# A change to a kernel

A Trainium2 kernel in Tile for eight cores. Each change is traced through the code before it is run; then its result is given, and at the end why.

## The inputs

From the reference program:

~~~python
kernel_name = 'mk_seq_postln_d2_jaxref_r8_812db2'
~~~

The reference program's inputs, by name, type and shape, before any split over the cores:

~~~text
L0_attn_x: bfloat16 [4, 512, 512]
L0_attn_wq: bfloat16 [512, 4096]
L0_attn_wk: bfloat16 [512, 1024]
L0_attn_wv: bfloat16 [512, 1024]
L0_attn_wo: bfloat16 [4096, 512]
L0_ffn_w12: bfloat16 [1024, 512]
L0_ffn_b12: bfloat16 [1024]
L0_ffn_w3: bfloat16 [512, 512]
L0_ffn_b3: bfloat16 [512]
L1_attn_w_attn: bfloat16 [512, 1536]
L1_attn_b_attn: bfloat16 [1536]
L1_attn_w_proj: bfloat16 [512, 512]
L1_attn_b_proj: bfloat16 [512]
L1_ffn_w12: bfloat16 [1024, 512]
L1_ffn_b12: bfloat16 [1024]
L1_ffn_w3: bfloat16 [512, 512]
L1_ffn_b3: bfloat16 [512]
~~~

## The kernel

This version passes the check below.

~~~python
import math
import ml_dtypes
import numpy as np
import concourse.bass as bass
import concourse.tile as tile
from concourse import mybir
from concourse.libnrt import (
    TRN2_NUM_CORES_PER_NODE,
    PhysicalAddress,
    get_dma_mask_from_physical,
    logical_to_physical_core_id,
)
BF = mybir.dt.bfloat16
F32 = mybir.dt.float32
ACTF = mybir.ActivationFunctionType
OP = mybir.AluOpType
PE, ACT, DVE, POOL, SP = (
    mybir.EngineType.PE,
    mybir.EngineType.Activation,
    mybir.EngineType.DVE,
    mybir.EngineType.Pool,
    mybir.EngineType.SP,
)
EPS = 1e-5
C8 = ("core_a", "core_b", "hbm")
def input_shard_spec():
    spec = {"L0_attn_x": (("core_a", "core_b"), None, None), "L0_attn_wo": ("hbm", None)}
    for n in "qkv":
        spec[f"L0_attn_w{n}"] = (None, "hbm")
    for l in range(2):
        spec[f"L{l}_ffn_w12"] = (C8, None)
        spec[f"L{l}_ffn_w3"] = (C8, None)
    return spec
def _consts():
    half = 64
    inv = 10000.0 ** (-np.arange(half, dtype=np.float64) / half)
    pos = np.arange(512, dtype=np.float64)
    ang = pos[None, :] * inv[:, None]
    cos = np.tile(np.cos(ang), (2, 1))
    sin = np.tile(np.sin(ang), (2, 1))
    i = np.arange(128)
    low = (i[:, None] <= i[None, :]).astype(np.float64)
    upp = (i[:, None] > i[None, :]).astype(np.float64)
    slopes = (2.0 ** (-0.25)) ** np.arange(1, 33, dtype=np.float64)
    def wtab(delta):
        return np.exp(slopes[None, :] * (i[:, None] + delta - 64.0))
    bf, fp = [], []
    off = {}
    for par in range(2):
        sg = np.concatenate([sin[:64], -sin[64:]], 0)
        parts = [
            ("ident", np.eye(128)), ("cos", cos), ("sin", sg),
            ("low", low), ("upp", upp),
            ("w0", wtab(0)), ("w3", wtab(-384 if par == 0 else -128)),
            ("w4", wtab(-256)), ("w5F", wtab(-128) * par), ("w5L", wtab(-128) * (1 - par)),
        ]
        o = 0
        for n, a in parts:
            off[n] = (o, a.shape[1])
            o += a.shape[1]
        bf.append(np.concatenate([a for _, a in parts], 1))
        vm = np.zeros((128, 4))
        for v in range(4):
            vm[:, v] = ((i % 64) // 16 == v) / 16.0
        fparts = [("vm", vm), ("sa", np.full((128, 1), 1.0 - par)), ("sb", np.full((128, 1), float(par))),
                  ("mhalf", np.full((128, 1), -0.5))]
        o = 0
        for n, a in fparts:
            off[n] = (o, a.shape[1])
            o += a.shape[1]
        fp.append(np.concatenate([a for _, a in fparts], 1))
    ex = []
    for par in range(2):
        blocks = (0, 1, 2, 3) if par == 0 else (1, 0, None, 2)
        tabs = []
        for qb in ((0, 3) if par == 0 else (1, 2)):
            for kb in blocks:
                rel = (i[None, :] - i[:, None] + ((kb or 0) - qb) * 128).astype(np.float64)
                tabs.append(np.where((rel <= 0) & (kb is not None), rel, -1e30))
        tabs.append(np.tile(slopes[None, :], (128, 1)))
        tabs.append((i[:, None] // 16 == np.arange(8)[None, :]).astype(np.float64))
        ex.append(np.concatenate(tabs, 1))
    off["ex"] = np.stack(ex).astype(np.float32)
    return (np.stack(bf).astype(np.float32).astype(ml_dtypes.bfloat16),
            np.stack(fp).astype(np.float32), off)
def kernel(tc: tile.TileContext, ins: dict, outs: list) -> None:
    nc = tc.nc
    out = outs[0]
    cbf, cfp, off = _consts()
    cbf_d = nc.inline_tensor(cbf, name="cbf")
    cfp_d = nc.inline_tensor(cfp, name="cfp")
    NB, NF = cbf.shape[2], cfp.shape[2]
    cex_d = nc.inline_tensor(off["ex"], name="cex")
    pid = nc.partition_id()
    par = pid % 2
    from contextlib import ExitStack
    with ExitStack() as ctx:
        sb = ctx.enter_context(tc.tile_pool(name="sb", bufs=1))
        wk2 = ctx.enter_context(tc.tile_pool(name="wk2", bufs=2))
        class Banks:
            def __init__(self, *pools):
                self.pools, self.n = list(pools), 0
            def tile(self, shape, dtype, name="b"):
                self.n += 1
                return self.pools[self.n % len(self.pools)].tile(shape, dtype, name=name)
        pso = Banks(ctx.enter_context(tc.tile_pool(name="pso", bufs=1, space=bass.MemoryType.PSUM)))
        class Turns:
            def __init__(self, pool, **banks):
                self.pool, self.banks, self.n = pool, banks, {}
            def tile(self, shape, dtype, name):
                n = self.n[name] = (self.n.get(name, -1) + 1) % self.banks[name]
                return self.pool.tile(shape, dtype, name=f"{name}{n}")
        ps_cm = tc.tile_pool(name="ps", bufs=1, space=bass.MemoryType.PSUM)
        ps = Turns(ps_cm.__enter__(), pj=2, s=2, po=3)
        l0w = ctx.enter_context(tc.tile_pool(name="l0w", bufs=1))
        l0_cm = tc.tile_pool(name="l0", bufs=1)
        l0 = Turns(l0_cm.__enter__(), rq=2, ru=2, rw_=2, pt0_=3, pt1_=3, an=2)
        l0a_cm = tc.tile_pool(name="l0a", bufs=1)
        l0a = l0a_cm.__enter__()
        x = ins["L0_attn_x"]
        xs = l0a.tile([128, 4, 512], BF, name="xs")
        cb = sb.tile([128, NB], BF, name="cb")
        cf = sb.tile([128, NF], F32, name="cf")
        def cst(n):
            o, w = off[n]
            return (cf if n in ("vm", "sa", "sb", "mhalf") else cb)[:, o:o + w]
        c1 = off["cos"][0]
        junk = sb.tile([128, 512], BF, name="junk")
        nc.vector.memset(junk[:], 0.0)
        early = sb.tile([128, 1], F32, name="early")
        c2 = off["low"][0]
        wk = l0a.tile([128, 4, 512], BF, name="wk")
        wv = l0a.tile([128, 4, 512], BF, name="wv")
        wq = [l0a.tile([128, 4, 512], BF, name=f"wq{g}") for g in range(4)]
        wo = l0w.tile([128, 16, 512], BF, name="wo")
        nc.scalar.dma_start(out=cb[:, 0:c1], in_=cbf_d[0, :, 0:c1])
        nc.scalar.activation(early[:], junk[:, 0:1], ACTF.Exp)
        for j in range(2):
            nc.sync.dma_start(out=xs[:, 2 * j:2 * j + 2, :],
                                              in_=x[0, j * 256:(j + 1) * 256, :].rearrange("(a i) c -> i a c", a=2))
        def halves(dst, src, eng, i):
            eng.dma_start(out=dst[:, :, i * 256:(i + 1) * 256], in_=src[:, i * 256:(i + 1) * 256].rearrange("(k i) c -> i k c", i=128))
        halves(wk, ins["L0_attn_wk"], nc.sync, 0)
        halves(wq[0], ins["L0_attn_wq"], nc.sync, 0)
        nc.sync.dma_start(out=cb[:, c1:c2], in_=cbf_d[0, :, c1:c2])
        halves(wq[0], ins["L0_attn_wq"], nc.sync, 1)
        nc.sync.dma_start(out=wv[:], in_=ins["L0_attn_wv"].rearrange("(k i) c -> i k c", i=128))
        halves(wk, ins["L0_attn_wk"], nc.sync, 1)
        nc.sync.dma_start(out=cb[:, c2:NB], in_=cbf_d[bass.ds(par, 1), :, c2:NB].rearrange("a p n -> (a p) n"))
        nc.sync.dma_start(out=cf[:], in_=cfp_d[bass.ds(par, 1), :, :].rearrange("a p n -> (a p) n"))
        for g in range(1, 4):
            nc.sync.dma_start(out=wq[g][:], in_=ins["L0_attn_wq"][:, g * 512:(g + 1) * 512].rearrange("(k i) c -> i k c", i=128))
        xo = sb.tile([128, 2, 512], BF, name="xo")
        for i in range(2):
            nc.sync.dma_start(out=xo[:, i, :], in_=x[0, bass.ds((256 + par * 128) if i else 128 - par * 128, 128), :])
        ident = cst("ident")
        wn = l0a.tile([128, 2, 2, 512], BF, name="wn")
        for l in range(2):
            nc.sync.dma_start(out=wn[:, l, 0, :], in_=ins[f"L{l}_ffn_w12"][:, :])
            nc.sync.dma_start(out=wn[0:64, l, 1, :], in_=ins[f"L{l}_ffn_w3"][:, :])
        nc.sync.dma_start(out=wo[:], in_=ins["L0_attn_wo"].rearrange("(h d) c -> d h c", d=128))
        brow = sb.tile([128, 3, 512], BF, name="brow")
        nc.gpsimd.memset(brow[:], 0.0)
        bb = sb.tile([128, 3, 512], BF, name="bb")
        b2c = sb.tile([128, 2, 4], BF, name="b2c")
        b2f = sb.tile([128, 2, 4], F32, name="b2f")
        onesrow = sb.tile([128, 128], BF, name="onesrow")
        nc.gpsimd.memset(onesrow[:], 1.0)
        wap = sb.tile([128, 4, 2048], BF, name="wap")
        bqk = sb.tile([128, 4], BF, name="bqk")
        bqkf = sb.tile([128, 4], F32, name="bqkf")
        for l in range(2):
            nc.sync.dma_start(out=brow[0:1, l, :], in_=ins[f"L{l}_ffn_b12"][None, 0:512])
            nc.sync.dma_start(out=bb[:, 2 * l, :], in_=ins[f"L{l}_ffn_b3"][None, :].to_broadcast((128, 512)))
            with nc.allow_non_contiguous_dma(reason="bias columns"):
                nc.sync.dma_start(out=b2c[:, l, :], in_=ins[f"L{l}_ffn_b12"][512:1024].rearrange("(t i) -> i t", i=128))
        nc.sync.dma_start(out=wap[:, :, 0:1536], in_=ins["L1_attn_w_attn"].rearrange("(k i) c -> i k c", i=128))
        with nc.allow_non_contiguous_dma(reason="bias columns"):
            nc.sync.dma_start(out=bqk[:], in_=ins["L1_attn_b_attn"][0:512].rearrange("(t i) -> i t", i=128))
        nc.sync.dma_start(out=brow[0:1, 2, :], in_=ins["L1_attn_b_attn"][1024:1536][None, :])
        nc.sync.dma_start(out=bb[:, 1, :], in_=ins["L1_attn_b_proj"][None, :].to_broadcast((128, 512)))
        nc.sync.dma_start(out=wap[:, :, 1536:2048], in_=ins["L1_attn_w_proj"].rearrange("(k i) c -> i k c", i=128))
        nc.gpsimd.tensor_copy(bqkf[:], bqk[:])
        nc.gpsimd.tensor_copy(b2f[:], b2c[:])
        x1 = sb.tile([128, 2, 512], BF, name="x1")
        x2 = sb.tile([128, 2, 512], BF, name="x2")
        x3 = sb.tile([128, 2, 512], BF, name="x3")
        x4 = sb.tile([128, 2, 512], BF, name="x4")
        wsh = sb.tile([128, 2, 768], BF, name="wsh")
        wall = sb.tile([128, 8, 1536], BF, name="wall")
        def mm(o, a, b, start, stop, **kw):
            return nc.tensor.matmul(o, a, b, start=start, stop=stop, **kw)
        def ln_sums(psum, halves):
            st = wk2.tile([128, 2, 6], F32, name="lnst")
            n = 512 // halves
            for i in range(halves):
                nc.vector.bn_stats(st[:, i, :], psum[:, i * n:(i + 1) * n])
            return psum, st, halves
        def ln_stats(psum, halves=1, sums=None, neg=False):
            psum, st, halves = sums or ln_sums(psum, halves)
            mv = wk2.tile([128, 2], F32, name="lnmv")
            rs = wk2.tile([128, 1], F32, name="lnrs")
            nc.vector.bn_aggr(mv[:], st[:, 0:halves, :].rearrange("p a s -> p (a s)"))
            nc.vector.tensor_scalar(mv[:, 1:2], mv[:, 1:2], EPS, None, op0=OP.add)
            nc.gpsimd.tensor_tensor(rs[:], mv[:, 1:2], cst("mhalf"), op=OP.pow)
            if neg:
                nm = wk2.tile([128, 1], F32, name="lnnm")
                nc.vector.tensor_scalar(nm[:], mv[:, 0:1], -1.0, None, op0=OP.mult)
                return psum, nm, rs
            return psum, mv, rs
        def ln_apply(h, dst):
            psum, mv, rs = h
            nc.vector.tensor_scalar(dst, psum, mv[:, 0:1], rs[:], op0=OP.subtract, op1=OP.mult)
        def ln_apply_act(h, dst):
            psum, nm, rs = h
            sh = wk2.tile([128, 1], F32, name="lnsh")
            nc.gpsimd.tensor_tensor(sh[:], nm[:], rs[:], op=OP.mult)
            nc.scalar.activation(dst, psum, ACTF.Identity, scale=rs[:], bias=sh[:])
        def ok_count(oks, n, pool=None, name="o"):
            cnt = (pool or pso).tile([128, n], F32, name=name)
            for i, ok in enumerate(oks):
                mm(cnt[0:1, :], onesrow[:, 0:1], ok, i == 0, i == len(oks) - 1)
            return cnt, 128.0 * len(oks)
        def all_ok(count):
            cnt, full = count
            n = cnt.shape[1]
            each = wk2.tile([1, n], F32, name="each")
            total = wk2.tile([1, 1], F32, name="total")
            bad = wk2.tile([1, 1], mybir.dt.int32, name="bad")
            nc.scalar.activation(each[:], cnt[0:1, :], ACTF.Copy, accum_out=total[:])
            nc.scalar.activation(bad[:], total[:], ACTF.Copy, scale=-1.0, bias=full * n)
            return bad
        NODE = TRN2_NUM_CORES_PER_NODE
        def phys(node4):
            return [logical_to_physical_core_id(lg, node4, trn_type="TRN2") for lg in range(NODE)]
        same = phys(0) == phys(1)
        def arms(engines):
            for arm in tc.SwitchCoreId(engines, n=NODE if same else 4 * NODE):
                table = phys(arm.node_id_4 & 1)
                me = arm.pa.phys
                lg = table.index(me)
                yield lg % 8, me, table[lg - lg % 8:lg - lg % 8 + 8]
        def pair_exchange(pieces, outs_):
            with tc.collective(replica_groups=[list(range(8))], shared_outs=outs_, sems=1, alternate_barrier_sems=True) as cc:
                for r, me, chip in arms([POOL]):
                    to = chip[r ^ 1]
                    mask = get_dma_mask_from_physical(me, to)
                    assert bin(mask).count("1") == 16, hex(mask)
                    pa = PhysicalAddress.from_phys(to)
                    cc.remote_dma_fused([bass.RemoteDMATransfer(dma_engine_mask=mask, pieces=[
                        ([a], [bass.Dst(d, rid=pa.rid, pnc=pa.pnc, write_sem=cc.sems[0].sem)]) for a, d in pieces(r)])])
                cc.wait_inc(cc.sems[0], 16, acquire=outs_)
        part = sb.tile([128, 2, 512], BF, name="part")
        rx = sb.tile([128, 2, 512], BF, name="rx")
        xT = l0a.tile([128, 4, 512], BF, name="xT")
        def warm(dst, n, cols=512):
            for _ in range(n):
                mm(dst[:, 0:cols], junk[:, 0:128], junk[:, 0:cols], True, True)
        with tc.manual_schedule(engines={PE, ACT, DVE}):
            warm(pso.tile([128, 512], F32, name="o"), 6)
            for j in range(4):
                tp = ps.tile([128, 4, 128], BF, name="pj" if j % 2 == 0 else "s")
                for k in range(4):
                    nc.tensor.transpose(tp[:, k, :], xs[:, j, k * 128:(k + 1) * 128], ident)
                nc.vector.tensor_copy(xT[:, :, j * 128:(j + 1) * 128], tp[:])
        v1 = l0w.tile([128, 4, 4, 129], BF, name="v1")
        nc.gpsimd.memset(v1[:, :, :, 128], 1.0)
        at = l0w.tile([128, 4, 4, 4, 128], BF, name="at")
        kr = l0w.tile([128, 4, 512], BF, name="kr")
        qr = l0w.tile([128, 4, 4, 512], BF, name="qr")
        def rope(ps_, dst, pool):
            c, s = cst("cos"), cst("sin")
            qb_ = l0.tile([128, 512], BF, name="rq")
            u = l0.tile([128, 512], BF, name="ru")
            w = l0.tile([128, 512], BF, name="rw_")
            nc.scalar.copy(qb_[:], ps_)
            nc.vector.tensor_tensor(u[:], qb_[:], c, op=OP.mult)
            nc.vector.tensor_tensor(w[64:128], qb_[0:64], s[0:64], op=OP.mult)
            nc.vector.tensor_tensor(w[0:64], qb_[64:128], s[64:128], op=OP.mult)
            (nc.gpsimd if pool else nc.vector).tensor_tensor(dst, u[:], w[:], op=OP.add)
        def proj_k(g):
            pk = ps.tile([128, 512], F32, name="pj")
            n = 256 if g == 0 else 512
            for i in range(0, 512, n):
                for k in range(4):
                    mm(pk[:, i:i + n], wk[:, k, g * 128:(g + 1) * 128], xT[:, k, i:i + n], k == 0, k == 3)
            rope(pk[:], kr[:, g, :], g > 0)
        def proj_q(g, hi):
            pq = ps.tile([128, 512], F32, name="pj")
            for k in range(4):
                mm(pq[:], wq[g][:, k, hi * 128:(hi + 1) * 128], xT[:, k, :], k == 0, k == 3)
            rope(pq[:], qr[:, g, hi, :], hi < 3 if g == 0 else hi == 1)
        def proj_v(j):
            pvv = ps.tile([128, 512], F32, name="pj")
            for k in range(4):
                mm(pvv[:], xT[:, k, j * 128:(j + 1) * 128], wv[:, k, :], k == 0, k == 3)
            nc.scalar.copy(v1[:, j, :, 0:128], pvv[:].rearrange("i (v d) -> i v d", v=4))
        def share(l):
            tp = ps.tile([128, 768], BF, name="pj")
            for k in range(4):
                nc.tensor.transpose(tp[:, k * 128:(k + 1) * 128], wn[:, l, 0, k * 128:(k + 1) * 128], ident)
            for k in range(4):
                nc.tensor.transpose(tp[:, 512 + k * 64:512 + (k + 1) * 64], wn[0:64, l, 1, k * 128:(k + 1) * 128], ident[0:64, 0:64])
            nc.vector.tensor_copy(wsh[:, l, 0:512], tp[:, 0:512])
            nc.vector.tensor_scalar(wsh[:, l, 512:768], tp[:, 512:768], 0.5, None, op0=OP.mult)
        def gather_ffn():
            with tc.collective(replica_groups=[list(range(8))], shared_outs=[wall[:]], sems=1, alternate_barrier_sems=True) as cc:
                inc = cc.remote_dma_broadcast_einops(wall[:], wsh[:].rearrange("p l c -> p (l c)"),
                                                     remote_sem=cc.sems[0], repeat="R p f -> S p R f")
                cc.wait_inc(cc.sems[0], inc, acquire=[wall[:]])
        ptd, and_ = {}, {}
        rcs = sb.tile([128, 4, 4, 4], F32, name="rcs")
        def scores(g, b):
            for i, j in enumerate([b] if b == 0 else [b, b - 1]):
                s = ps.tile([128, 4, 128], F32, name="s")
                mm(s[:], kr[:, g, j * 128:(j + 1) * 128], qr[:, g, :, b * 128:(b + 1) * 128], True, True)
                pt = l0.tile([128, 4, 128], BF, name=f"pt{i}_")
                nc.scalar.activation(pt[:], s[:], ACTF.Exp, scale=128.0 ** -0.5)
                nc.gpsimd.affine_select(pt[:], pt[:], pattern=[[0, 4], [-1 if i else 1, 128]],
                                        compare_op=OP.is_gt if i else OP.is_ge, fill=0.0, base=0,
                                        channel_multiplier=1 if i else -1)
                ptd[g, b, j] = pt
        def pv(g, b):
            keys = [b] if b == 0 else [b, b - 1]
            an = and_[g, b] = l0.tile([128, 4, 128], BF, name="an")
            for gp in range(2):
                po = ps.tile([128, 2, 129], F32, name="po")
                for gi in range(2):
                    for i, j in enumerate(keys):
                        mm(po[:, gi, :], ptd[g, b, j][:, gp * 2 + gi, :], v1[:, j, g, :], i == 0, i == len(keys) - 1)
                rc = rcs[:, g, b, gp * 2:gp * 2 + 2]
                nc.vector.reciprocal(rc, po[:, :, 128])
                nc.vector.tensor_tensor(an[:, gp * 2:gp * 2 + 2, :], po[:, :, 0:128], rc[:, :, None].to_broadcast((128, 2, 128)), op=OP.mult)
        def att(g, b, last=False):
            tr = ps.tile([128, 4, 128], BF, name="po") if last else pso.tile([128, 4, 128], BF, name="o")
            for c in range(4):
                nc.tensor.transpose(tr[:, c, :], and_[g, b][:, c, :], ident)
            if last:
                nc.vector.tensor_copy(at[:, g, b, :, :], tr[:])
            else:
                nc.scalar.copy(at[:, g, b, :, :], tr[:])
        ORDER = (1, 0, 2, 3)
        mine = (par, 3 - par)
        theirs = (1 - par, 2 + par)
        acc = {}
        def wo_mm(own, i, lo, hi, name="pj", keep=False):
            if lo == 0:
                if not keep:
                    acc[bool(own), i] = (pso if name == "o" else ps).tile([128, 512], F32, name=name)
            blk = (mine if own else theirs)[i]
            for h in range(lo, hi):
                mm(acc[bool(own), i][:], at[:, h // 4, bass.ds(blk, 1), h % 4, :].rearrange("p a q -> p (a q)"), wo[:, h, :],
                   h == 0, h == 15 and not (own and i))
            if hi == 16 and not own:
                nc.vector.tensor_tensor(part[:, i, :], acc[bool(own), i][:], xo[:, i, :], op=OP.add)
        def l0_exact():
            with tc.tile_pool(name="fb", bufs=2) as fb:
                with tc.For_i(0, 4) as g, tc.For_i(0, 4) as h:
                    for b in range(4):
                        keys = [0] if b == 0 else [b - 1, b]
                        n = len(keys) * 128
                        s = ps.tile([128, 256], F32, name="s")
                        mm(s[:, 0:n], qr[:, bass.ds(g, 1), bass.ds(h, 1), b * 128:(b + 1) * 128].rearrange("p a c q -> p (a c q)"),
                           kr[:, bass.ds(g, 1), keys[0] * 128:keys[0] * 128 + n].rearrange("p a q -> p (a q)"), True, True)
                        sm = fb.tile([128, 256], F32, name="sm")
                        nc.vector.tensor_scalar(sm[:, 0:n], s[:, 0:n], 128.0 ** -0.5, None, op0=OP.mult)
                        if b:
                            nc.gpsimd.affine_select(sm[:, 0:128], sm[:, 0:128], pattern=[[1, 128]], compare_op=OP.is_gt,
                                                    fill=-3e38, base=0, channel_multiplier=-1)
                        nc.gpsimd.affine_select(sm[:, n - 128:n], sm[:, n - 128:n], pattern=[[-1, 128]], compare_op=OP.is_ge,
                                                fill=-3e38, base=0, channel_multiplier=1)
                        mx = fb.tile([128, 1], F32, name="mx")
                        sm_sum = fb.tile([128, 1], F32, name="sm_sum")
                        p_ = fb.tile([128, 256], BF, name="p_")
                        nc.vector.tensor_reduce(mx[:], sm[:, 0:n], mybir.AxisListType.X, OP.max)
                        nc.vector.tensor_scalar(mx[:], mx[:], -1.0, None, op0=OP.mult)
                        nc.scalar.activation(p_[:, 0:n], sm[:, 0:n], ACTF.Exp, bias=mx[:], accum_out=sm_sum[:])
                        nc.vector.reciprocal(sm_sum[:], sm_sum[:])
                        nc.vector.tensor_scalar(p_[:, 0:n], p_[:, 0:n], sm_sum[:], None, op0=OP.mult)
                        tp = ps.tile([128, 2, 128], BF, name="po")
                        pT = fb.tile([128, 2, 128], BF, name="pT")
                        for i in range(len(keys)):
                            nc.tensor.transpose(tp[:, i, :], p_[:, i * 128:(i + 1) * 128], ident)
                        nc.vector.tensor_copy(pT[:, 0:len(keys), :], tp[:, 0:len(keys), :])
                        o = ps.tile([128, 128], F32, name="s")
                        for i, j in enumerate(keys):
                            mm(o[:], v1[:, j, bass.ds(g, 1), 0:128].rearrange("p a d -> p (a d)"), pT[:, i, :], i == 0, i == len(keys) - 1)
                        nc.scalar.copy(at[:, bass.ds(g, 1), b, bass.ds(h, 1), :].rearrange("p a c q -> p (a c q)"), o[:])
                wo_mm(0, 0, 0, 16, "s")
                wo_mm(1, 0, 0, 16, keep=True)
        steps = [(g, b) for g in range(4) for b in ORDER]
        fill = {}
        for g in range(3):
            n = 4 * g
            fill[n] = [lambda g=g: proj_q(g + 1, 1)]
            fill[n + 1] = [lambda g=g: proj_q(g + 1, 2), lambda g=g: proj_q(g + 1, 3)]
            fill[n + 2] = [lambda g=g: proj_k(g + 2)] if g < 2 else []
            fill[n + 3] = [lambda g=g: proj_q(g + 2, 0)] if g < 2 else []
        fill[6] += [lambda: share(0)]
        fill[7] += [lambda: share(1), gather_ffn]
        fill[10] = [lambda: wo_mm(0, 0, 0, 4)]
        fill[11] = [lambda: wo_mm(0, 0, 4, 8)]
        fill[12] = [lambda: wo_mm(0, 0, 8, 12)]
        fill[13] = [lambda: wo_mm(1, 0, 0, 6)]
        fill[14] = [lambda: wo_mm(1, 0, 6, 9)]
        fill[15] = [lambda: wo_mm(1, 0, 9, 12)]
        with tc.manual_schedule(engines={PE, ACT, DVE}):
            proj_k(0)
            for hi in range(4):
                proj_q(0, hi)
            for j in range(2):
                proj_v(j)
            proj_k(1)
            scores(*steps[0])
            for j in range(2, 4):
                proj_v(j)
            proj_q(1, 0)
            for n, st in enumerate(steps):
                if n + 1 < 16:
                    scores(*steps[n + 1])
                pv(*st)
                for f in fill[n]:
                    f()
                if n and n < 15:
                    att(*steps[n - 1])
            ok = wk2.tile([128, 64], BF, name="ok")
            ok1 = wk2.tile([128, 64], BF, name="ok1")
            rflat = rcs[:].rearrange("p g b h -> p (g b h)")
            nc.vector.tensor_scalar(ok1[:], rflat, 1e-25, None, op0=OP.is_ge)
            nc.vector.scalar_tensor_tensor(ok[:], rflat, 1e20, ok1[:], op0=OP.is_le, op1=OP.mult)
            wo_mm(0, 0, 12, 16)
            cnt = ok_count([ok[:]], 64, ps, "s")
            att(*steps[14])
            bad = all_ok(cnt)
            att(*steps[15], last=True)
            wo_mm(1, 0, 12, 16)
        l0a_cm.__exit__(None, None, None)
        l0_cm.__exit__(None, None, None)
        l1 = ctx.enter_context(tc.tile_pool(name="l1", bufs=1, reuse_waits="tile"))
        wk3 = ctx.enter_context(tc.tile_pool(name="wk3", bufs=2, reuse_waits="tile"))
        def trans(src, name, pool, pname, act):
            tp = pool.tile([128, 4, 128], BF, name=pname)
            for k in range(4):
                nc.tensor.transpose(tp[:, k, :], src[:, k * 128:(k + 1) * 128], ident)
            d = wk3.tile([128, 4, 128], BF, name=name)
            if act:
                nc.scalar.copy(d[:], tp[:])
            else:
                nc.vector.tensor_copy(d[:], tp[:])
            return d
        def norm1(i):
            if i == 0:
                y = wk3.tile([128, 512], F32, name="y", bufs=1)
                nc.vector.tensor_tensor(y[:], acc[True, 0][:], rx[:, 0, :], op=OP.add)
            else:
                y = acc[True, i]
                mm(y[:], ident, rx[:, i, :], False, True)
            return ln_stats(y[:], neg=i == 1)
        def h_tiles(*pools):
            n = 4 // len(pools)
            return [p.tile([128, n, 128], F32, name="s" if p is pss else "h") for p in pools]
        def ffn_h(l, u, xt, hu, ms=range(4)):
            n = 4 // len(hu)
            for m in ms:
                o = hu[m // n][:, m % n, :]
                for k in range(4):
                    mm(o, wall[:, u * 4 + m, l * 768 + k * 128:l * 768 + (k + 1) * 128], xt[:, k, :], k == 0, u == 1 and k == 3)
                if u == 0:
                    mm(o, brow[:, l, m * 128:(m + 1) * 128], onesrow[:], False, True)
            return hu
        def flat(ap):
            return ap.rearrange("i t q -> i (t q)")
        def ffn_g(h0):
            return ffn_g2(ffn_th(h0), h0)
        def ffn_th(h0):
            ths = []
            for p, h in enumerate(h0):
                th = wk3.tile([128, 4 // len(h0), 128], BF, name=f"th{len(h0)}{p}", bufs=1)
                nc.scalar.activation(th[:], h[:], ACTF.Tanh, scale=0.5)
                ths.append(th)
            return ths
        def ffn_g2(ths, h0):
            n = 4 // len(ths)
            gs = []
            for p, (th, h) in enumerate(zip(ths, h0)):
                g = wk3.tile([128, n, 128], BF, name=f"g{len(ths)}{p}")
                nc.vector.scalar_tensor_tensor(g[:], th[:], 1.0, h[:], op0=OP.add, op1=OP.mult)
                gs += [g[:, i, :] for i in range(n)]
            return gs
        def ffn_x4(l, g, h1, x4T=None, ms=range(4)):
            if x4T is None:
                x4T = wk3.tile([128, 4, 128], BF, name="x4T")
            n = 4 // len(h1)
            for m in ms:
                nc.vector.scalar_tensor_tensor(x4T[:, m, :], h1[m // n][:, m % n, :], b2f[:, l, m:m + 1], g[m], op0=OP.add, op1=OP.mult)
            return x4T
        xr = l1.tile([128, 2, 2, 512], BF, name="xr")
        def biased(n, i, xin):
            nc.gpsimd.tensor_tensor(xr[:, n % 2, i, :], xin, bb[:, n, :], op=OP.add)
        def residual(n, i, pool=None, name="o"):
            o = (pool or pso).tile([128, 512], F32, name=name)
            mm(o[:], ident, xr[:, n % 2, i, :], True, False)
            return o
        def ffn_mm(l, o, x4T, ms=range(4)):
            for m in ms:
                mm(o[:], x4T[:, m, :], wall[:, :, l * 768 + 512 + m * 64:l * 768 + 512 + (m + 1) * 64], False, m == 3)
        def ffn_o(l, o, x4T, ms=range(4), neg=False):
            ffn_mm(l, o, x4T, ms)
            return ln_stats(o[:], neg=neg)
        kT = l1.tile([128, 2, 4, 128], BF, name="kT")
        vt = l1.tile([128, 2, 512], BF, name="vt")
        rk = l1.tile([128, 2, 4, 128], BF, name="rk")
        rv = l1.tile([128, 2, 512], BF, name="rv")
        qb = l1.tile([128, 2, 4, 128], BF, name="qb")
        qm = l1.tile([128, 2, 4, 4, 128], BF, name="qm")
        qX = l1.tile([128, 4, 4, 128], BF, name="qX")
        def proj_qk(u, xt, pool, name="h"):
            pp = pool.tile([128, 4, 128], F32, name=name)
            for t in range(4):
                for k in range(4):
                    mm(pp[:, t, :], wap[:, k, u * 512 + t * 128:u * 512 + (t + 1) * 128], xt[:, k, :], k == 0, k == 3)
            return pp
        def qkv_k(b, xt, pool, name="h"):
            pk = proj_qk(1, xt, pool, name)
            nc.scalar.copy(kT[:, b, :, :], pk[:])
        def qkv_v1(xt, ks, pv_=None):
            if pv_ is None:
                pv_ = PB.tile([128, 512], F32, name="o")
                mm(pv_[:], onesrow[:], brow[:, 2, :], True, False)
            for k in ks:
                mm(pv_[:], xt[:, k, :], wap[:, k, 1024:1536], False, k == 3)
            return pv_
        def qkv_v(b, xt):
            nc.scalar.copy(vt[:, b, :], qkv_v1(xt, range(4))[:])
        def qkv_q(b, xt, pool):
            pq = proj_qk(0, xt, pool)
            nc.vector.tensor_tensor(qb[:, b, :, :], pq[:], bqkf[:][:, :, None].to_broadcast((128, 4, 128)), op=OP.add)
            if b == 0:
                one_head(qm[:, b], qb[:, b])
        def one_head(dst, q):
            for v in range(4):
                nc.vector.tensor_scalar(dst[:, :, v, :], q, cst("vm")[:, v:v + 1], None, op0=OP.mult)
        def weighted(i, vsrc, wn_, eng, sel=None):
            w = l1.tile([128, 32, 18], BF, name=f"vw{i}")
            wc = cst(wn_)
            if sel:
                nc.gpsimd.tensor_copy(w[:, :, 17], cst(sel).to_broadcast((128, 32)))
            else:
                nc.gpsimd.memset(w[:, :, 17], 1.0)
            nc.gpsimd.tensor_copy(w[:, :, 16], wc)
            eng.tensor_tensor(w[:, :, 0:16], vsrc.rearrange("i (h d) -> i h d", d=16),
                              wc[:, :, None].to_broadcast((128, 32, 16)), op=OP.mult)
            return w
        def l1_scores(t, q, ksrc, name="pt"):
            s = pss.tile([128, 2, 4, 128], F32, name="s")
            for r in range(2):
                mm(s[:, r, :, :], ksrc[r * 64:(r + 1) * 64, t, :], q[r * 64:(r + 1) * 64], True, True)
            pt = wk3.tile([128, 2, 4, 128], BF, name=name, bufs=4)
            nc.scalar.activation(pt[:], s[:], ACTF.Exp)
            return pt
        def mask_half(pt):
            nc.vector.tensor_tensor(pt[:, 0], pt[:, 0], cst("low")[:, None, :].to_broadcast((128, 4, 128)), op=OP.mult)
            nc.gpsimd.affine_select(pt[:, 1], pt[:, 1], pattern=[[0, 4], [1, 128]], compare_op=OP.is_ge, fill=0.0, base=0, channel_multiplier=-1)
        def mask_all(pt):
            for r in range(2):
                nc.vector.tensor_tensor(pt[:, r], pt[:, r], cst("low")[:, None, :].to_broadcast((128, 4, 128)), op=OP.mult)
        def new_av(pool):
            return pool.tile([128, 512], F32, name="o")
        def heads(av):
            return av[:, 0:144].rearrange("i (h d) -> i h d", d=18)
        def idle(av, n):
            mm(av[:, 144:144 + n], junk[:, 0:128], junk[:, 0:n], False, True, skip_group_check=True)
        def l1_pv(av, t, pt, vw, first, last):
            for hh in range(8):
                mm(heads(av)[:, hh, :], pt[:, hh // 4, hh % 4, :], vw[:, t * 8 + hh, :], first and hh == 0, last, skip_group_check=True)
        ao = l1.tile([128, 2, 512], BF, name="ao")
        rw = l1.tile([128, 2, 4, 8], F32, name="rw")
        us = l1.tile([128, 2, 4, 8], F32, name="us")
        def finish(b, t, av):
            o = heads(av)
            nc.vector.reciprocal(rw[:, b, t], o[:, :, 16])
            nc.vector.tensor_copy(us[:, b, t], o[:, :, 17])
            nc.vector.tensor_tensor(ao[:, b, t * 128:(t + 1) * 128].rearrange("i (h d) -> i h d", d=16),
                                    o[:, :, 0:16], rw[:, b, t][:, :, None].to_broadcast((128, 8, 16)), op=OP.mult)
        def l1_exact():
            with tc.tile_pool(name="fb", bufs=1) as fb:
                cx = fb.tile([128, 1064], F32, name="cx")
                nc.sync.dma_start(out=cx[:], in_=cex_d[bass.ds(par, 1), :, :].rearrange("a p n -> (a p) n"))
                ks = (kT[:, 0], rk[:, 0], rk[:, 1], kT[:, 1])
                vs = (vt[:, 0], rv[:, 0], rv[:, 1], vt[:, 1])
                with tc.For_i(0, 4) as t, tc.For_i(0, 8) as hh, tc.For_i(0, 2) as b:
                    qh = fb.tile([128, 128], BF, name="qh")
                    nc.vector.tensor_scalar(qh[:], qb[:, bass.ds(b, 1), bass.ds(t, 1), :].rearrange("p a c q -> p (a c q)"),
                                            cx[:, bass.ds(hh + 1056, 1)], None, op0=OP.mult)
                    s = pss.tile([128, 4, 128], F32, name="s")
                    for j in range(4):
                        mm(s[:, j, :], qh[:], ks[j][:, bass.ds(t, 1), :].rearrange("p a q -> p (a q)"), True, True)
                    sm = fb.tile([128, 512], F32, name="sm")
                    nc.vector.tensor_scalar(sm[:], cx[:, bass.ds(b * 512, 512)], cx[:, bass.ds(t * 8 + hh + 1024, 1)], None, op0=OP.mult)
                    nc.vector.scalar_tensor_tensor(sm[:], flat(s[:]), 1.0 / 16, sm[:], op0=OP.mult, op1=OP.add)
                    mx = fb.tile([128, 1], F32, name="mx")
                    tot = fb.tile([128, 1], F32, name="tot")
                    p_ = fb.tile([128, 512], BF, name="p_")
                    nc.vector.tensor_reduce(mx[:], sm[:], mybir.AxisListType.X, OP.max)
                    nc.vector.tensor_scalar(mx[:], mx[:], -1.0, None, op0=OP.mult)
                    nc.scalar.activation(p_[:], sm[:], ACTF.Exp, bias=mx[:], accum_out=tot[:])
                    nc.vector.reciprocal(tot[:], tot[:])
                    nc.vector.tensor_scalar(p_[:], p_[:], tot[:], None, op0=OP.mult)
                    pT = trans(p_, "aT", pss, "s", False)
                    o = PA.tile([128, 16], F32, name="o")
                    for j in range(4):
                        mm(o[:], pT[:, j, :], vs[j][:, bass.ds(t * 128 + hh * 16, 16)], j == 0, j == 3)
                    nc.vector.tensor_copy(ao[:, bass.ds(b, 1), bass.ds(t * 128 + hh * 16, 16)].rearrange("p a d -> p (a d)"), o[:])
                with tc.For_i(0, 2) as b:
                    def row(ap):
                        return ap[:, bass.ds(b, 1), :].rearrange("p a c -> p (a c)")
                    aT = trans(row(ao), "aT", pss, "s", False)
                    o = PA.tile([128, 512], F32, name="o")
                    mm(o[:], ident, xr[:, 1, bass.ds(b, 1), :].rearrange("p a c -> p (a c)"), True, False)
                    ln_apply(proj(o, aT), row(x3))
                for i in range(2):
                    biased(2, i, x3[:, i, :])
                xt = trans(x3[:, 0, :], "xt", pss, "s", False)
                h0, h1 = [pss.tile([128, 4, 128], F32, name="s") for _ in range(2)]
                with tc.For_i(0, 4) as m:
                    for u, hu in enumerate((h0, h1)):
                        hm = hu[:, bass.ds(m, 1), :].rearrange("p a q -> p (a q)")
                        for k in range(4):
                            mm(hm, wall[:, bass.ds(m + u * 4, 1), 768 + k * 128:896 + k * 128].rearrange("p a c -> p (a c)"), xt[:, k, :], k == 0, u == 1 and k == 3)
                        if u == 0:
                            mm(hm, brow[:, 1, bass.ds(m * 128, 128)], onesrow[:], False, True)
                ffn_x4(1, ffn_g([h0]), [h1], x4T)
                mm(st["o"][:], ident, x3[:, 0, :], False, True)
                c_o(range(3))
        st = {}
        x4T = l1.tile([128, 4, 128], BF, name="x4F")
        def c_o(ms):
            if 0 in ms:
                mm(st["o"][:], ident, xr[:, 0, 0, :], True, False)
            ffn_mm(1, st["o"], x4T, ms)
        def proj_res(i, o):
            mm(o[:], ident, xr[:, 1, i, :], True, False)
        def proj_mm(o, aT, ks):
            for k in ks:
                mm(o[:], aT[:, k, :], wap[:, k, 1536:2048], False, k == 3)
        def proj(o, aT):
            proj_mm(o, aT, range(4))
            return ln_stats(o[:])
        with tc.If(nc.values_load(bad[:], min_val=0, max_val=24576) > 0):
            l0_exact()
        pair_exchange(lambda r: [(part[:, 0, :], rx[:, 0, :])], [rx[:, 0]])
        with tc.manual_schedule(engines={PE, ACT, DVE}):
            wo_mm(0, 1, 0, 16)
        pair_exchange(lambda r: [(part[:, 1, :], rx[:, 1, :])], [rx[:, 1]])
        every = [wo[:, 0:8, :], wap[:].rearrange("p k c -> p (k c)")[:, 0:4096].rearrange("p (r c) -> p r c", r=8)]
        def gather(cc, b):
            near = [(range(1, 4), slice(0, 512), cc.sems[b])]
            if b == 0:
                far = [(range(4, 8), slice(0, 512), cc.sems[2])]
            else:
                far = [(range(4, 8), slice(i * 256, i * 256 + 256), cc.sems[3 + i]) for i in range(2)]
            for r, me, chip in arms([POOL, SP] if b == 0 else [POOL, SP, ACT]):
                if r == 0:
                    second = nc.scalar if b else nc.sync
                    ov = out.rearrange("q (k p) c -> p q k c", p=128)
                    ev = every[b][:].rearrange("p (q s) c -> p q s c", s=2)
                    k0, k1 = (0, 3)[b], (1, 2)[b]
                    nc.sync.dma_start(out=ov[:, 0, k0, :], in_=x4[:, b, :])
                    if b == 0:
                        cc.wait_entry_barrier(synchronizes=[e[:] for e in every])
                    for ranks, cs, sem in near + far:
                        n = sum(bin(get_dma_mask_from_physical(chip[q], me)).count("1") for q in ranks)
                        cc.wait_inc(sem, n, acquire=[every[b][:, ranks[0]:ranks[-1] + 1, cs]])
                        q0, q1 = ranks[0] // 2, ranks[-1] // 2 + 1
                        second.dma_start(out=ov[:, q0:q1, k1, cs], in_=ev[:, q0:q1, 1, cs])
                        q0 = (ranks[0] + 1) // 2
                        nc.sync.dma_start(out=ov[:, q0:q1, k0, cs], in_=ev[:, q0:q1, 0, cs])
                else:
                    pa = PhysicalAddress.from_phys(chip[0])
                    for ranks, cs, sem in near + far:
                        if r in ranks:
                            cc.remote_dma_fused([bass.RemoteDMATransfer(
                                dma_engine_mask=get_dma_mask_from_physical(me, chip[0]), src=x4[:, b, cs],
                                dst=bass.Dst(every[b][:, r, cs], rid=pa.rid, pnc=pa.pnc, write_sem=sem.sem))])
        with tc.manual_schedule(engines={PE, ACT, DVE}):
            wo_mm(1, 1, 0, 4, "o")
            lnF = norm1(0)
            ln_apply(lnF, x1[:, 0, :])
            biased(0, 0, x1[:, 0, :])
            xtF = trans(x1[:, 0, :], "xt", ps, "s", True)
            wo_mm(1, 1, 4, 16)
            lnL = norm1(1)
        ps_cm.__exit__(None, None, None)
        pss = ctx.enter_context(tc.tile_pool(name="pss", bufs=2, space=bass.MemoryType.PSUM, reuse_waits="tile"))
        pso.pools.append(ctx.enter_context(tc.tile_pool(name="pso2", bufs=1, space=bass.MemoryType.PSUM, reuse_waits="tile")))
        psh = Banks(*(ctx.enter_context(tc.tile_pool(name=f"psh{i}", bufs=1, space=bass.MemoryType.PSUM, reuse_waits="tile")) for i in range(2)))
        PA, PB = pso.pools
        HA, HB = psh.pools
        with tc.manual_schedule(engines={PE, ACT, DVE}):
            h0 = ffn_h(0, 0, xtF, h_tiles(HA, pss))
            th = ffn_th(h0)
            ln_apply_act(lnL, x1[:, 1, :])
            biased(0, 1, x1[:, 1, :])
            gF = ffn_g2(th, h0)
            h1 = ffn_h(0, 1, xtF, h_tiles(HB, pss))
            x4F = ffn_x4(0, gF, h1)
            o = residual(0, 0, PB)
            xtL = trans(x1[:, 1, :], "xt", PA, "o", True)
            lnF = ffn_o(0, o, x4F, range(4), True)
            h0 = ffn_h(0, 0, xtL, h_tiles(HA, pss))
            th = ffn_th(h0)
            ln_apply_act(lnF, x2[:, 0, :])
            biased(1, 0, x2[:, 0, :])
            gL = ffn_g2(th, h0)
            h1 = ffn_h(0, 1, xtL, h_tiles(HB, pss))
            o = residual(0, 1, PA)
            x4L = ffn_x4(0, gL, h1)
            xtF = trans(x2[:, 0, :], "xt2", PB, "o", True)
            lnL = ffn_o(0, o, x4L, range(4), True)
            qkv_k(0, xtF, HA)
            qkv_q(0, xtF, HB)
            ln_apply_act(lnL, x2[:, 1, :])
            biased(1, 1, x2[:, 1, :])
            v = qkv_v1(xtF, (0, 1))
            xtL = trans(x2[:, 1, :], "xt2", PA, "o", True)
            qkv_v1(xtF, (2, 3), v)
            nc.scalar.copy(vt[:, 0, :], v[:])
        pair_exchange(lambda r: [(flat(kT[:, 0, :, :]), flat(rk[:, 0, :, :])), (vt[:, 0, :], rv[:, 0, :])], [rk[:, 0], rv[:, 0]])
        with tc.manual_schedule(engines={PE, ACT, DVE}):
            oF = HA.tile([128, 512], F32, name="h")
            proj_res(0, oF)
            pts = [l1_scores(t, qm[:, 0, t], kT[:, 0]) for t in (0, 1)]
            qkv_k(1, xtL, PA, "o")
        pair_exchange(lambda r: [(flat(kT[:, r % 2, :, :]), flat(rk[:, 1, :, :]))], [rk[:, 1]])
        with tc.manual_schedule(engines={PE, ACT, DVE}):
            vwF = weighted(0, vt[:, 0, :], "w0", nc.gpsimd)
            vw2 = weighted(2, vt[:, 0, :], "w3", nc.gpsimd)
            vw3 = weighted(3, rv[:, 0, :], "w4", nc.gpsimd)
            qkv_q(1, xtL, HB)
            pts.append(l1_scores(2, qm[:, 0, 2], kT[:, 0]))
            qkv_v(1, xtL)
        pair_exchange(lambda r: [(vt[:, r % 2, :], rv[:, 1, :])], [rv[:, 1]])
        with tc.manual_schedule(engines={PE, ACT, DVE, POOL}):
            pts.append(l1_scores(3, qm[:, 0, 3], kT[:, 0]))
            one_head(qX, qb[:, bass.ds(1 - par, 1), :].rearrange("p a t q -> p (a t) q"))
            vwXF = weighted(4, rv[:, 1, :], "w5F", nc.vector, "sb")
            for pt in pts:
                mask_half(pt)
            one_head(qm[:, 1], qb[:, 1])
            oL = HB.tile([128, 512], F32, name="h")
            proj_res(1, oL)
            warm(PA.tile([128, 512], F32, name="o"), 1)
            vwXL = weighted(5, rv[:, 1, :], "w5L", nc.gpsimd, "sa")
            vwL = weighted(1, vt[:, 1, :], "w0", nc.gpsimd)
            jobs = [("X", t) for t in range(4)] + [(n, t) for t in range(4) for n in (1, 2, 3)]
            avs, pt = {}, {}
            st["o"], st["oL"] = oF, oL
            def sc(k):
                kind, t = jobs[k]
                if kind == "X":
                    pt[k] = l1_scores(t, qX[:, t], rk[:, 1], "ptx")
                else:
                    pt[k] = l1_scores(t, qm[:, 1, t], {1: kT[:, 1], 2: kT[:, 0], 3: rk[:, 0]}[kind])
            def pv_x(t):
                avs[t] = new_av(PB if t == 3 else PA)
                l1_pv(avs[t], t, pt[t], vwXL, True, False)
            def pv(k):
                kind, t = jobs[k]
                if kind == "X":
                    av = new_av((PA, PB)[t % 2])
                    l1_pv(av, t, pts[t], vwF, True, False)
                    l1_pv(av, t, pt[k], vwXF, False, True)
                    idle(av, 192)
                    finish(0, t, av)
                    return
                l1_pv(avs[t], t, pt[k], {1: vwL, 2: vw2, 3: vw3}[kind], False, kind == 1)
                if kind == 1:
                    if t == 1:
                        idle(avs[t], 368)
                    finish(1, t, avs[t])
            def f_trans():
                st["aT"] = trans(ao[:, 0, :], "aT", PB, "o", False)
            def f_proj(ks):
                proj_mm(st["o"], st["aT"], ks)
            def f_ln():
                st["ln"] = ln_stats(st["o"][:])
            def f_x3():
                ln_apply(st["ln"], x3[:, 0, :])
                biased(2, 0, x3[:, 0, :])
            def f_trans2():
                st["xt"] = trans(x3[:, 0, :], "xt", PB, "o", False)
            def f_h(u, ms):
                if ("h", u) not in st:
                    st["h", u] = h_tiles(pss, pss) if u else h_tiles(HA)
                ffn_h(1, u, st["xt"], st["h", u], ms)
            def l_trans(ks):
                n = len(ks)
                tp = PA.tile([128, 4, 128], BF, name="o")
                for k in ks:
                    nc.tensor.transpose(tp[:, k, :], ao[:, 1, k * 128:(k + 1) * 128], ident)
                aT = wk3.tile([128, n, 128], BF, name=f"aL{n}", bufs=1)
                nc.vector.tensor_copy(aT[:], tp[:, ks[0]:ks[0] + n, :])
                return {k: aT[:, i, :] for i, k in enumerate(ks)}
            def l_proj(ks):
                for k in ks:
                    mm(oL[:], st["aL"][k], wap[:, k, 1536:2048], False, k == 3)
            extra = {4: [f_trans], 5: [lambda: f_proj((0, 1))], 6: [lambda: f_proj((2, 3)), f_ln, f_x3],
                     9: [f_trans2], 10: [lambda: f_h(0, (0, 1))], 13: [lambda: st.update(aL=l_trans((0, 1, 2)))],
                     14: [lambda: f_h(0, (2, 3)), lambda: st.update(th=ffn_th(st["h", 0]))],
                     15: [lambda: l_proj((0, 1, 2))]}
            masks = {4: [4], 5: [7], 10: [10], 12: [13]}
            sc(0)
            sc(1)
            warm(PB.tile([128, 512], F32, name="o"), 3)
            for k, (kind, t) in enumerate(jobs):
                if k + 2 < 16:
                    sc(k + 2)
                if kind == 1 and t < 3:
                    pv_x(t)
                elif kind == 2 and t == 3:
                    pv_x(t)
                if kind == 3:
                    pv(k)
                    pv(k - 2)
                elif kind != 1:
                    pv(k)
                for f in extra.get(k, []):
                    f()
                for j in masks.get(k, ()):
                    mask_all(pt[j])
                if k in (7, 8):
                    idle(avs[t], 368)
            rflat, uflat = [a[:].rearrange("i b t h -> i (b t h)") for a in (rw, us)]
            ok = [wk2.tile([128, 64], BF, name=f"ok{i}") for i in range(3)]
            nc.gpsimd.tensor_scalar(ok[0][:], rflat, 1e-30, None, op0=OP.is_ge)
            nc.gpsimd.tensor_scalar(ok[1][:], rflat, 1e28, None, op0=OP.is_le)
            nc.gpsimd.tensor_scalar(ok[2][:], uflat, 1e4, None, op0=OP.is_le)
            st["aL"] = l_trans((3,))
            st["g"] = ffn_g2(st["th"], st["h", 0])
            f_h(1, (0,))
            l_proj((3,))
            lnL = ln_stats(oL[:], neg=True)
            f_h(1, (1, 2, 3))
            cnt = ok_count([a[:] for a in ok], 64, PA)
            bad = all_ok(cnt)
            ffn_x4(1, st["g"], st["h", 1], x4T, range(3))
            st["o"] = PB.tile([128, 512], F32, name="o")
            c_o(range(3))
            ln_apply_act(lnL, x3[:, 1, :])
            ffn_x4(1, st["g"], st["h", 1], x4T, (3,))
            biased(2, 1, x3[:, 1, :])
        with tc.If(nc.values_load(bad[:], min_val=0, max_val=24576) > 0):
            l1_exact()
        with tc.manual_schedule(engines={PE, ACT, DVE}):
            xt = trans(x3[:, 1, :], "xt", PA, "o", False)
            c_o((3,))
            h0 = ffn_h(1, 0, xt, h_tiles(HA, HB))
            lnF = ln_stats(st["o"][:], neg=True)
            g = ffn_g(h0)
            ln_apply_act(lnF, x4[:, 0, :])
        with tc.collective(replica_groups=[list(range(8))], shared_outs=[e[:] for e in every], sems=5, alternate_barrier_sems=True) as cc:
            gather(cc, 0)
            with tc.manual_schedule(engines={PE, ACT, DVE}):
                h1 = ffn_h(1, 1, xt, h_tiles(pss, pss))
                x4L = ffn_x4(1, g, h1)
                o = residual(2, 1, PA)
                ln_apply(ffn_o(1, o, x4L), x4[:, 1, :])
            gather(cc, 1)
~~~

## The check

Each version is built for the chip and then run in the instruction-level simulator with its race detector on. The run must end, and the outputs must be finite and agree with the reference within bounds. A version can fail by a data race, a semaphore race, a deadlock, NaN or inf, wrong values, a read of memory that it has not written, or a refusal by the build. The simulator fills memory that was never written with NaN and refuses most reads of bytes that still belong to an earlier tile. Tile gives a tile its slot at its first write; tiles of one tag take their slots in the order in which the code first writes them, while other ready work may be reordered; a deadlock over slots is found when the kernel is built.

## Change 1, to the kernel above

~~~diff
--- before.py
+++ after.py
@@ -507,6 +507,7 @@
         def ffn_o(l, o, x4T, ms=range(4), neg=False):
             ffn_mm(l, o, x4T, ms)
             return ln_stats(o[:], neg=neg)
+        st = {}
         kT = l1.tile([128, 2, 4, 128], BF, name="kT")
         vt = l1.tile([128, 2, 512], BF, name="vt")
         rk = l1.tile([128, 2, 4, 128], BF, name="rk")
@@ -522,7 +523,7 @@
             return pp
         def qkv_k(b, xt, pool, name="h"):
             pk = proj_qk(1, xt, pool, name)
-            nc.scalar.copy(kT[:, b, :, :], pk[:])
+            (nc.vector.tensor_copy if b else nc.scalar.copy)(kT[:, b, :, :], pk[:])
         def qkv_v1(xt, ks, pv_=None):
             if pv_ is None:
                 pv_ = PB.tile([128, 512], F32, name="o")
@@ -531,7 +532,7 @@
                 mm(pv_[:], xt[:, k, :], wap[:, k, 1024:1536], False, k == 3)
             return pv_
         def qkv_v(b, xt):
-            nc.scalar.copy(vt[:, b, :], qkv_v1(xt, range(4))[:])
+            nc.vector.tensor_copy(vt[:, b, :], qkv_v1(xt, range(4))[:])
         def qkv_q(b, xt, pool):
             pq = proj_qk(0, xt, pool)
             nc.vector.tensor_tensor(qb[:, b, :, :], pq[:], bqkf[:][:, :, None].to_broadcast((128, 4, 128)), op=OP.add)
@@ -551,11 +552,12 @@
             eng.tensor_tensor(w[:, :, 0:16], vsrc.rearrange("i (h d) -> i h d", d=16),
                               wc[:, :, None].to_broadcast((128, 32, 16)), op=OP.mult)
             return w
-        def l1_scores(t, q, ksrc, name="pt"):
+        def l1_scores(t, q, ksrc):
             s = pss.tile([128, 2, 4, 128], F32, name="s")
             for r in range(2):
                 mm(s[:, r, :, :], ksrc[r * 64:(r + 1) * 64, t, :], q[r * 64:(r + 1) * 64], True, True)
-            pt = wk3.tile([128, 2, 4, 128], BF, name=name, bufs=4)
+            st["n"] = (st.get("n", -1) + 1) % 8
+            pt = wk3.tile([128, 2, 4, 128], BF, name=f"pt{st['n']}", bufs=1)
             nc.scalar.activation(pt[:], s[:], ACTF.Exp)
             return pt
         def mask_half(pt):
@@ -632,7 +634,6 @@
                 ffn_x4(1, ffn_g([h0]), [h1], x4T)
                 mm(st["o"][:], ident, x3[:, 0, :], False, True)
                 c_o(range(3))
-        st = {}
         x4T = l1.tile([128, 4, 128], BF, name="x4F")
         def c_o(ms):
             if 0 in ms:
@@ -737,12 +738,11 @@
             vw2 = weighted(2, vt[:, 0, :], "w3", nc.gpsimd)
             vw3 = weighted(3, rv[:, 0, :], "w4", nc.gpsimd)
             qkv_q(1, xtL, HB)
-            pts.append(l1_scores(2, qm[:, 0, 2], kT[:, 0]))
+            pts += [l1_scores(t, qm[:, 0, t], kT[:, 0]) for t in (2, 3)]
+            one_head(qX, qb[:, bass.ds(1 - par, 1), :].rearrange("p a t q -> p (a t) q"))
             qkv_v(1, xtL)
         pair_exchange(lambda r: [(vt[:, r % 2, :], rv[:, 1, :])], [rv[:, 1]])
         with tc.manual_schedule(engines={PE, ACT, DVE, POOL}):
-            pts.append(l1_scores(3, qm[:, 0, 3], kT[:, 0]))
-            one_head(qX, qb[:, bass.ds(1 - par, 1), :].rearrange("p a t q -> p (a t) q"))
             vwXF = weighted(4, rv[:, 1, :], "w5F", nc.vector, "sb")
             for pt in pts:
                 mask_half(pt)
@@ -758,7 +758,7 @@
             def sc(k):
                 kind, t = jobs[k]
                 if kind == "X":
-                    pt[k] = l1_scores(t, qX[:, t], rk[:, 1], "ptx")
+                    pt[k] = l1_scores(t, qX[:, t], rk[:, 1])
                 else:
                     pt[k] = l1_scores(t, qm[:, 1, t], {1: kT[:, 1], 2: kT[:, 0], 3: rk[:, 0]}[kind])
             def pv_x(t):
@@ -811,9 +811,11 @@
             masks = {4: [4], 5: [7], 10: [10], 12: [13]}
             sc(0)
             sc(1)
-            warm(PB.tile([128, 512], F32, name="o"), 3)
+            warm(PB.tile([128, 512], F32, name="o"), 2)
+            sc(2)
+            sc(3)
             for k, (kind, t) in enumerate(jobs):
-                if k + 2 < 16:
+                if 1 < k < 14:
                     sc(k + 2)
                 if kind == 1 and t < 3:
                     pv_x(t)
~~~

### Trace

1. Hunks in order.
 - `st = {}` moves up ahead of `l1_scores`; the later `st = {}` goes. It is a Python dict only.
 - `qkv_k` copies PSUM `pk` to `kT[:, b]` on Vector when `b` is 1, on Scalar when `b` is 0.
 - `qkv_v` copies PSUM to `vt[:, b, :]` on Vector.
 - `l1_scores` loses `name`; the probability tiles change from tags `pt` (bufs=4) and `ptx` (bufs=4) to eight tags `pt0`..`pt7`, one slot each, picked by a counter modulo 8.
 - `pts` gets t=2 and t=3 together, and `one_head(qX, ...)` moves ahead of `qkv_v(1, xtL)` and of the exchange of `vt`.
 - `sc` drops the `"ptx"` argument.
 - `sc(2)` and `sc(3)` move before the loop, the warm count goes from 3 to 2, and the loop guard becomes `1 < k < 14`.

2. `st`: is a key read before it is set, or lost? The users include `st["n"]` in `l1_scores`, `st["o"], st["oL"] = oF, oL`, closures called later, and later statements in the sections. Only one `st = {}` remains, before all of them, so the counter survives from the first score to the last. `"n"` clashes with no other key (`o`, `oL`, `aT`, `aL`, `ln`, `xt`, `th`, `g`, tuples). Closed.

3. `(nc.vector.tensor_copy if b else nc.scalar.copy)(kT[:, b, :, :], pk[:])`: is a Vector read of PSUM legal here? The Trainium skill's PSUM page gives VectorE reads of PSUM at any dtype, and the write goes to SBUF in bf16. There is one PSUM input. Tile tracks the accesses for the remote send that follows, as it does for other producers. The same holds for `vt`. Closed.

4. `one_head(qX, qb[:, bass.ds(1 - par, 1), :]...)` now follows `qkv_q(1, xtL, HB)`. Are both halves of `qb` written? `qb[:, 0]` comes from `qkv_q(0, xtF, HB)` and `qb[:, 1]` from the `qkv_q(1, ...)` three statements above it. Both are Vector writes ahead of it in code order. Closed.

5. The fourth `pts` score reads `qm[:, 0, 3]` and `kT[:, 0]`, both written in the earlier sections. Its `s` tile rotates in `pss` (bufs=2), and the two earlier ones are released by their `Exp`. Closed.

6. Loop guard: which scores are issued? Before the loop: 0, 1, 2, 3. In the loop, k=2..13 gives 4..15. All 16 are issued, each once. `sc(2)` needs the `s` slot of `sc(0)`, freed by its `Exp`; `sc(3)` likewise needs that of `sc(1)`. No `pv` stands between, and those four exponentials use new probability slots, so they wait on nothing behind them. Closed.

7. Probability slots by hand. `pts[0..3]` take n=0..3, so `pt0`..`pt3`. `sc(j)` takes (4+j) mod 8:
 - `sc(0..3)` (kind X): `pt4`, `pt5`, `pt6`, `pt7`.
 - `sc(4..7)`: `pt0`..`pt3`.
 - `sc(8..11)`: `pt4`..`pt7`.
 - `sc(12..15)`: `pt0`..`pt3`.

 Jobs 4..15 are (1,0),(2,0),(3,0),(1,1),(2,1),(3,1),(1,2),(2,2),(3,2),(1,3),(2,3),(3,3).

8. Last readers of `pts[0..3]`: `l1_pv(av, t, pts[t], vwF, True, False)` in `pv(0..3)`, at k=0..3. `sc(4)` reuses `pt0` at k=2, `sc(5)` `pt1` at k=3, `sc(6)` `pt2` at k=4, `sc(7)` `pt3` at k=5. Each stands after its reader in the code. Closed for these four.

9. Last readers of the X tiles. Does `pv(k)` at k=0..3 finish with them? No: `pv_x(t)` also reads them, through `l1_pv(avs[t], t, pt[t], vwXL, True, False)`. The calls are `if kind == 1 and t < 3: pv_x(t)` and `elif kind == 2 and t == 3: pv_x(t)`. So `pt[0]` is last read at k=4, `pt[1]` at k=7, `pt[2]` at k=10, `pt[3]` at k=14.

10. Compare with reuse.
 - `sc(8)` reuses `pt4` at k=6, after k=4. Safe.
 - `sc(9)` reuses `pt5` at k=7. The code puts `sc(k + 2)` ahead of `pv_x(1)` in that trip. Does this stall for ever? The score matmuls write `s` only; the `Exp` of job 9 waits for the release of `pt[1]`. On the PE the next items are `pv_x(1)` and then the rest, none of which needs that `Exp` before `pv(9)` at k=9. It drains.
 - `sc(10)` reuses `pt6` at k=8, while `pt[2]` is read until k=10.
 - `sc(11)` reuses `pt7` at k=9, while `pt[3]` is read until k=14.

11. Follow `sc(10)`. The section is `tc.manual_schedule(engines={PE, ACT, DVE, POOL})`, so each of these engines keeps code order. The `Exp` of job 10 on ACT waits for `pv_x(2)` on the PE at k=10. In trip 10 the PE first meets `sc(12)`, which needs an `s` slot from `pss` with bufs=2. The two latest `s` tiles are those of jobs 10 and 11. The first is freed only by the waiting `Exp` of job 10, the second by the `Exp` of job 11, which is behind it on ACT. The PE therefore stops at `sc(12)` before reaching `pv_x(2)`. The cycle is: `sc(12)` matmul waits on `Exp` 10, which waits on the release of `pt[2]`, which waits on `pv_x(2)`, which stands behind `sc(12)`.

12. Could the first cycle be avoided by another reading of the slots? The second one stands apart from `pss`. `Exp` 11 waits for the release of `pt[3]`, read by `pv_x(3)` at k=14. At k=11, `pv(11)` (kind 2, t=2) makes the PE read `pt[11]`, the output of `Exp` 11, three trips before `pv_x(3)`. PE waits on ACT and ACT on a later PE instruction. The loop has no reordering freedom on PE or ACT.

13. Could this appear instead as a silent overwrite or stale read? Tile holds a slot until every accessor of the earlier tile is done, so `pt7` is not handed over while `pv_x(3)` is outstanding. The result is a wait, not a race or wrong numbers. In the unchanged code, `ptx` with four slots held the four X tiles for the whole loop without sharing them with the `pt` rotation; dropping that separation is what closes the cycles.

14. Remaining place: `warm(..., 2)` writes junk products into a scratch `PB` tile, which nothing reads. Harmless. SBUF: eight slots before, eight of the same size after; no growth.

15. Weighing: steps 2 to 6 and 14 close. Steps 11 and 12 give two cycles over slots that hold on every schedule, since PE and ACT follow code order. The forecast is a deadlock, most likely found when the kernel is built.

Verdict before the run: it deadlocks (chance of passing: 3 in 100).

### Result

The version deadlocked.

~~~text
concourse.bass_interp.DeadlockException: Deadlock detected!
Tile pt6_4464 (needed by I-4465, InstActivation from kernel.py::561) is waiting for a slot of tag 'pt6' (without tag= or offset=, a tile's tag is its name) of pool 'wk3' (bufs=1); all of that tag's slots are held by pt6_4270.
Tile s_4507 (needed by I-4508, InstMatmult from kernel.py::192) is waiting for a slot of tag 's' (without tag= or offset=, a tile's tag is its name) of pool 'pss' (bufs=2); all of that tag's slots are held by s_4461, s_4475.
If the tiles on a line above must be live at the same time, raise bufs= for their tag or give some of them another tag.
Core 0, ins I-4479, InstActivation from kernel.py::561 deadlocked waiting for instruction I-4465, InstActivation from kernel.py::561 to start in instruction I-4479
Core 0, ins I-4509, InstMatmult from kernel.py::192 deadlocked waiting for instruction I-4508, InstMatmult from kernel.py::192 to start in instruction I-4509
Core 0, ins I-4511, InstActivation from kernel.py::561 deadlocked waiting for instruction I-4509, InstMatmult from kernel.py::192 to complete in instruction I-4511
Core 0, ins I-4511, InstActivation from kernel.py::561 deadlocked waiting for instruction I-4508, InstMatmult from kernel.py::192 to complete in instruction I-4511
Core 0, ins I-4511, InstActivation from kernel.py::561 deadlocked waiting for instruction I-4479, InstActivation from kernel.py::561 to start in instruction I-4511
Core 0, ins I-4513, InstMatmult from kernel.py::192 deadlocked waiting for instruction I-4509, InstMatmult from kernel.py::192 to start in instruction I-4513
Core 0, ins I-4516, InstMatmult from kernel.py::192 deadlocked waiting for instruction I-4513, InstMatmu
~~~

## Trying a fix

Step 11 found this: `pt6_4464`, wanted by I-4465, meets job 2's `pt6_4270`, while `s_4507` for I-4508 finds `s_4461` and `s_4475` held. The repair must keep `pt4` to `pt7` with the X jobs, which also removes step 12's cycle.

~~~diff
--- before.py
+++ after.py
@@ -557,6 +557,6 @@
             for r in range(2):
                 mm(s[:, r, :, :], ksrc[r * 64:(r + 1) * 64, t, :], q[r * 64:(r + 1) * 64], True, True)
-            st["n"] = (st.get("n", -1) + 1) % 8
-            pt = wk3.tile([128, 2, 4, 128], BF, name=f"pt{st['n']}", bufs=1)
+            st["n"] = st.get("n", -1) + 1
+            pt = wk3.tile([128, 2, 4, 128], BF, name=f"pt{st['n'] if st['n'] < 8 else st['n'] % 4}", bufs=1)
             nc.scalar.activation(pt[:], s[:], ACTF.Exp)
             return pt
~~~

Counts 0 to 7 still serve `pts` and the X jobs; counts 8 to 19 serve jobs 4 to 15 from `pt0` to `pt3`. Jobs 8, 11 and 14 wait for `pv(4)`, `pv(7)` and `pv(10)` in their own trips, with no later score in between, so all three drain. The eight slots keep their size. The remaining risk is a second fault in the moved `qX` work or the Vector copies, which looks small. Chance of passing: 90 in 100.

The patched version passed the check.

The pass confirms that the deadlock is gone; the patched version was not run on a chip. It cures the fault. "The repair must keep `pt4` to `pt7` with the X jobs" asks too much: `pt4` and `pt5` could serve jobs 8 and 9, by step 10, since only `pt6` and `pt7` close a cycle. The patch gives up that reuse and the eight-way rotation. A longer rotation that leaves out `pt6` and `pt7` is another place to mend.

## Why change 1 failed

The rule, from the code and the message, is that a slot passes on only after its old tile's last reader. An engine that keeps code order under `tc.manual_schedule` can therefore not stand before that reader on work that needs the new tile, or a buffer that the new tile's producer frees; here that buffer is the `s` slot that job 12's matmul wants. Before the change, the `ptx` tag with `bufs=4` protected these lines: the four X tiles had slots that no later score took.

On a chip. The build stops while the instructions are being ordered, so no program exists and nothing reaches a chip.

The trace in hindsight. The forecast was right. Step 11 decided it.

Step 10 contains one false clause on job 9's Exp: "none of which needs that `Exp` before `pv(9)` at k=9". `sc(11)`, which opens trip 9 ahead of `pv(9)`, needs it first, because with two `s` slots it takes job 9's. That is still after `pv_x(1)` in trip 7, so the step's close stands. Step 4 also miscounts: `qkv_q(1, xtL, HB)` is two statements above `one_head(qX, ...)`, not three, which leaves its close unchanged.

The second cycle, in step 12 (`pt7`, `pv_x(3)` at k=14), is not named in the message and was not run alone. The patched version lacks it, since no later score takes `pt4` to `pt7` from the X tiles.

To carry over. When tiles with different lifetimes are put in one slot rotation, list for each reuse the trip of the old tile's last reader. Check that no in-order engine must pass a wait on the new tile, on a buffer its producer frees, or on work queued in order behind that producer, before reaching that reader.
